# Expert gather and scatter on the GpSimd queue: index staging in one copy per group, and per-row-block interleaving of scatter-add with the gather two groups ahead

A Trainium2 kernel in raw Bass, reviewed for correctness before it was run.

## The reference

~~~python
import numpy as np
import jax
import jax.numpy as jnp
def _softmax(x, axis=-1):
    return jax.nn.softmax(x, axis=axis)
def _gelu(x):
    return jax.nn.gelu(x, approximate=True)
def _silu(x):
    return jax.nn.silu(x)
def _sigmoid(x):
    return jax.nn.sigmoid(x)
def _layernorm(x, axis=-1, eps=1e-05):
    m = jnp.mean(x, axis=axis, keepdims=True)
    v = jnp.var(x, axis=axis, keepdims=True)
    return (x - m) / jnp.sqrt(v + eps)
def _scatter_add(tgt, idx, src, axis=0):
    return tgt.at[idx].add(src)
def _segment_sum(src, seg, n):
    return jax.ops.segment_sum(src, seg, n)
kernel_name = 'mk_seq_postln_d2_jaxref_r8_fd3b53'
def setup_inputs(seed: int=0):
    np.random.seed(seed)
    _w = jnp.asarray
    def _L0_attn_setup():
        import jax, jax.numpy as jnp
        import numpy as np
        EPS = 1e-06
        key = jax.random.key(seed)
        kx, kw = jax.random.split(key)
        B, L, D = (4, 1024, 128)
        x = jax.random.normal(kx, (B, L, D), dtype=jnp.float32)
        W = jax.random.normal(kw, (D, 3 * D), dtype=jnp.float32) * 0.02
        return {'x': x, 'W': W}
    _L0_attn_in = _L0_attn_setup()
    def _L0_ffn_setup():
        import jax, jax.numpy as jnp
        import numpy as np
        E = 32
        K = 4
        H = 128
        I = 64
        B, S = (2, 256)
        T = B * S
        C = 128
        ROUTED_SCALE = 1.0
        def _silu_and_mul(gu):
            g, u = jnp.split(gu, 2, axis=-1)
            return jax.nn.silu(g) * u
        key = jax.random.key(seed)
        ks = jax.random.split(key, 6)
        s = 0.02
        return {'hidden_states': jax.random.normal(ks[0], (B, S, H), jnp.float32), 'gate_w': jax.random.normal(ks[1], (E, H), jnp.float32) * s, 'w_gate_up': jax.random.normal(ks[2], (E, H, 2 * I), jnp.float32) * s, 'w_down': jax.random.normal(ks[3], (E, I, H), jnp.float32) * s, 'shared_w_gate_up': jax.random.normal(ks[4], (H, 2 * I), jnp.float32) * s, 'shared_w_down': jax.random.normal(ks[5], (I, H), jnp.float32) * s}
    _L0_ffn_in = _L0_ffn_setup()
    def _L1_attn_setup():
        import jax, jax.numpy as jnp
        import numpy as np
        D_MODEL, D_STATE, D_CONV, EXPAND = (128, 16, 4, 2)
        D_INNER = EXPAND * D_MODEL
        BATCH, SEQ = (1, 512)
        def _selective_ssm(x, x_proj_w, dt_proj_w, dt_proj_b, A_log, D):
            xp = x @ x_proj_w.T
            dt_raw = xp[..., :1]
            B = xp[..., 1:D_STATE + 1]
            C = xp[..., D_STATE + 1:]
            dt = jax.nn.softplus(dt_raw @ dt_proj_w.T + dt_proj_b)
            A = -jnp.exp(A_log)
            dA = jnp.exp(jnp.einsum('bld,dn->bldn', dt, A))
            dBx = (dt * x)[..., None] * B[:, :, None, :]
            def step(h, inp):
                dA_t, dBx_t, C_t = inp
                h = dA_t * h + dBx_t
                y = jnp.einsum('bdn,bn->bd', h, C_t)
                return (h, y)
            h0 = jnp.zeros((x.shape[0], D_INNER, D_STATE), x.dtype)
            _, ys = jax.lax.scan(step, h0, (dA.transpose(1, 0, 2, 3), dBx.transpose(1, 0, 2, 3), C.transpose(1, 0, 2)))
            y = ys.transpose(1, 0, 2)
            return y + x * D
        key = jax.random.key(seed)
        ks = jax.random.split(key, 8)
        s_in = 1.0 / np.sqrt(D_MODEL)
        s_xi = 1.0 / np.sqrt(D_INNER)
        A_log = jnp.log(jnp.tile(jnp.arange(1, D_STATE + 1, dtype=jnp.float32)[None, :], (D_INNER, 1)))
        return {'x': jax.random.normal(ks[0], (BATCH, SEQ, D_MODEL), jnp.float32), 'in_proj_w': jax.random.normal(ks[1], (2 * D_INNER, D_MODEL), jnp.float32) * s_in, 'conv_w': jax.random.normal(ks[2], (D_INNER, 1, D_CONV), jnp.float32) * 0.5, 'conv_b': jnp.zeros((D_INNER,), jnp.float32), 'x_proj_w': jax.random.normal(ks[3], (2 * D_STATE + 1, D_INNER), jnp.float32) * s_xi, 'dt_proj_w': jax.random.normal(ks[4], (D_INNER, 1), jnp.float32), 'dt_proj_b': jax.random.normal(ks[5], (D_INNER,), jnp.float32) * 0.1, 'A_log': A_log, 'D': jnp.ones((D_INNER,), jnp.float32), 'out_proj_w': jax.random.normal(ks[6], (D_MODEL, D_INNER), jnp.float32) * s_xi}
    _L1_attn_in = _L1_attn_setup()
    def _L1_ffn_setup():
        import jax, jax.numpy as jnp
        import numpy as np
        from jax import lax
        D = 128
        H = 176
        E = 8
        K = 2
        ROUTER_SCALE = 1.0
        def _expert(x, w1, b1, w3, b3, w2, b2):
            h = jax.nn.silu((x @ w1 + b1) * (x @ w3 + b3))
            return h @ w2 + b2
        key = jax.random.key(seed)
        ks = jax.random.split(key, 16)
        s = 0.02
        inp = {'x': jax.random.normal(ks[0], (2, 256, D), dtype=jnp.float32), 'gate_w': jax.random.normal(ks[1], (E, D), dtype=jnp.float32) * s, 'gate_b': jax.random.normal(ks[2], (E,), dtype=jnp.float32) * s, 'w1': jax.random.normal(ks[3], (E, D, H), dtype=jnp.float32) * s, 'b1': jax.random.normal(ks[4], (E, H), dtype=jnp.float32) * s, 'w3': jax.random.normal(ks[5], (E, D, H), dtype=jnp.float32) * s, 'b3': jax.random.normal(ks[6], (E, H), dtype=jnp.float32) * s, 'w2': jax.random.normal(ks[7], (E, H, D), dtype=jnp.float32) * s, 'b2': jax.random.normal(ks[8], (E, D), dtype=jnp.float32) * s, 'sw1': jax.random.normal(ks[9], (D, H), dtype=jnp.float32) * s, 'sb1': jax.random.normal(ks[10], (H,), dtype=jnp.float32) * s, 'sw3': jax.random.normal(ks[11], (D, H), dtype=jnp.float32) * s, 'sb3': jax.random.normal(ks[12], (H,), dtype=jnp.float32) * s, 'sw2': jax.random.normal(ks[13], (H, D), dtype=jnp.float32) * s, 'sb2': jax.random.normal(ks[14], (D,), dtype=jnp.float32) * s}
        return inp
    _L1_ffn_in = _L1_ffn_setup()
    _d = {'L0_attn_x': _L0_attn_in['x'], 'L0_attn_W': _L0_attn_in['W'], 'L0_ffn_gate_w': _L0_ffn_in['gate_w'], 'L0_ffn_w_gate_up': _L0_ffn_in['w_gate_up'], 'L0_ffn_w_down': _L0_ffn_in['w_down'], 'L0_ffn_shared_w_gate_up': _L0_ffn_in['shared_w_gate_up'], 'L0_ffn_shared_w_down': _L0_ffn_in['shared_w_down'], 'L1_attn_in_proj_w': _L1_attn_in['in_proj_w'], 'L1_attn_conv_w': _L1_attn_in['conv_w'], 'L1_attn_conv_b': _L1_attn_in['conv_b'], 'L1_attn_x_proj_w': _L1_attn_in['x_proj_w'], 'L1_attn_dt_proj_w': _L1_attn_in['dt_proj_w'], 'L1_attn_dt_proj_b': _L1_attn_in['dt_proj_b'], 'L1_attn_A_log': _L1_attn_in['A_log'], 'L1_attn_D': _L1_attn_in['D'], 'L1_attn_out_proj_w': _L1_attn_in['out_proj_w'], 'L1_ffn_gate_w': _L1_ffn_in['gate_w'], 'L1_ffn_gate_b': _L1_ffn_in['gate_b'], 'L1_ffn_w1': _L1_ffn_in['w1'], 'L1_ffn_b1': _L1_ffn_in['b1'], 'L1_ffn_w3': _L1_ffn_in['w3'], 'L1_ffn_b3': _L1_ffn_in['b3'], 'L1_ffn_w2': _L1_ffn_in['w2'], 'L1_ffn_b2': _L1_ffn_in['b2'], 'L1_ffn_sw1': _L1_ffn_in['sw1'], 'L1_ffn_sb1': _L1_ffn_in['sb1'], 'L1_ffn_sw3': _L1_ffn_in['sw3'], 'L1_ffn_sb3': _L1_ffn_in['sb3'], 'L1_ffn_sw2': _L1_ffn_in['sw2'], 'L1_ffn_sb2': _L1_ffn_in['sb2']}
    _x0 = _d['L0_attn_x']
    _d['L0_attn_x'] = jax.random.normal(jax.random.fold_in(jax.random.key(seed), 1), (16, 512, 128), dtype=_x0.dtype)
    del _x0
    return _d
def reference(L0_attn_x, L0_attn_W, L0_ffn_gate_w, L0_ffn_w_gate_up, L0_ffn_w_down, L0_ffn_shared_w_gate_up, L0_ffn_shared_w_down, L1_attn_in_proj_w, L1_attn_conv_w, L1_attn_conv_b, L1_attn_x_proj_w, L1_attn_dt_proj_w, L1_attn_dt_proj_b, L1_attn_A_log, L1_attn_D, L1_attn_out_proj_w, L1_ffn_gate_w, L1_ffn_gate_b, L1_ffn_w1, L1_ffn_b1, L1_ffn_w3, L1_ffn_b3, L1_ffn_w2, L1_ffn_b2, L1_ffn_sw1, L1_ffn_sb1, L1_ffn_sw3, L1_ffn_sb3, L1_ffn_sw2, L1_ffn_sb2):
    def _L0_attn_ref(x, W):
        import jax, jax.numpy as jnp
        import numpy as np
        EPS = 1e-06
        D = x.shape[-1]
        qkv = x @ W
        q, k, v = jnp.split(qkv, 3, axis=-1)
        q = jax.nn.elu(q) + 1.0
        k = jax.nn.elu(k) + 1.0
        KV = jnp.einsum('bld,blh->bhd', k, v)
        k_sum = k.sum(axis=1)
        Z = 1.0 / (jnp.einsum('bld,bd->bl', q, k_sum) + EPS)
        V = jnp.einsum('bld,bhd,bl->blh', q, KV, Z)
        return V
    def _L0_ffn_ref(hidden_states, gate_w, w_gate_up, w_down, shared_w_gate_up, shared_w_down):
        import jax, jax.numpy as jnp
        import numpy as np
        E = 32
        K = 4
        H = 128
        I = 64
        B, S = (2, 256)
        T = B * S
        C = 128
        ROUTED_SCALE = 1.0
        def _silu_and_mul(gu):
            g, u = jnp.split(gu, 2, axis=-1)
            return jax.nn.silu(g) * u
        b, s, h = hidden_states.shape
        x = hidden_states.reshape(-1, h)
        t = x.shape[0]
        logits = x @ gate_w.T
        probs = jax.nn.softmax(logits, axis=-1)
        topk_w, topk_idx = jax.lax.top_k(probs, K)
        topk_w = topk_w / jnp.sum(topk_w, axis=-1, keepdims=True)
        topk_w = topk_w * ROUTED_SCALE
        e_flat = topk_idx.reshape(-1)
        w_flat = topk_w.reshape(-1)
        t_flat = jnp.repeat(jnp.arange(t), K)
        order = jnp.argsort(e_flat)
        e_s, w_s, t_s = (e_flat[order], w_flat[order], t_flat[order])
        counts = jax.ops.segment_sum(jnp.ones_like(e_s), e_s, num_segments=E)
        starts = jnp.cumsum(counts) - counts
        pos = jnp.arange(t * K) - starts[e_s]
        slot = jnp.minimum(pos, C)
        buf = jnp.zeros((E, C + 1, h), x.dtype).at[e_s, slot].set(x[t_s])
        gu = jnp.einsum('ech,ehi->eci', buf[:, :C], w_gate_up)
        expert_out = jnp.einsum('eci,eih->ech', _silu_and_mul(gu), w_down)
        expert_out = jnp.pad(expert_out, ((0, 0), (0, 1), (0, 0)))
        gate = jnp.where(pos < C, w_s, 0.0)[:, None]
        routed = jnp.zeros_like(x).at[t_s].add(expert_out[e_s, slot] * gate)
        shared = _silu_and_mul(x @ shared_w_gate_up) @ shared_w_down
        return (routed + shared).reshape(b, s, h)
    def _L1_attn_ref(x, in_proj_w, conv_w, conv_b, x_proj_w, dt_proj_w, dt_proj_b, A_log, D, out_proj_w):
        import jax, jax.numpy as jnp
        import numpy as np
        D_MODEL, D_STATE, D_CONV, EXPAND = (128, 16, 4, 2)
        D_INNER = EXPAND * D_MODEL
        BATCH, SEQ = (1, 512)
        def _selective_ssm(x, x_proj_w, dt_proj_w, dt_proj_b, A_log, D):
            xp = x @ x_proj_w.T
            dt_raw = xp[..., :1]
            B = xp[..., 1:D_STATE + 1]
            C = xp[..., D_STATE + 1:]
            dt = jax.nn.softplus(dt_raw @ dt_proj_w.T + dt_proj_b)
            A = -jnp.exp(A_log)
            dA = jnp.exp(jnp.einsum('bld,dn->bldn', dt, A))
            dBx = (dt * x)[..., None] * B[:, :, None, :]
            def step(h, inp):
                dA_t, dBx_t, C_t = inp
                h = dA_t * h + dBx_t
                y = jnp.einsum('bdn,bn->bd', h, C_t)
                return (h, y)
            h0 = jnp.zeros((x.shape[0], D_INNER, D_STATE), x.dtype)
            _, ys = jax.lax.scan(step, h0, (dA.transpose(1, 0, 2, 3), dBx.transpose(1, 0, 2, 3), C.transpose(1, 0, 2)))
            y = ys.transpose(1, 0, 2)
            return y + x * D
        xz = x @ in_proj_w.T
        xi, z = jnp.split(xz, 2, axis=-1)
        xc = jax.lax.conv_general_dilated(xi.transpose(0, 2, 1), conv_w, window_strides=(1,), padding=[(D_CONV - 1, 0)], feature_group_count=D_INNER, dimension_numbers=('NCH', 'OIH', 'NCH'))
        xc = (xc + conv_b[None, :, None]).transpose(0, 2, 1)
        xc = jax.nn.silu(xc)
        y = _selective_ssm(xc, x_proj_w, dt_proj_w, dt_proj_b, A_log, D)
        y = y * jax.nn.silu(z)
        return y @ out_proj_w.T
    def _L1_ffn_ref(x, gate_w, gate_b, w1, b1, w3, b3, w2, b2, sw1, sb1, sw3, sb3, sw2, sb2):
        import jax, jax.numpy as jnp
        import numpy as np
        from jax import lax
        D = 128
        H = 176
        E = 8
        K = 2
        ROUTER_SCALE = 1.0
        def _expert(x, w1, b1, w3, b3, w2, b2):
            h = jax.nn.silu((x @ w1 + b1) * (x @ w3 + b3))
            return h @ w2 + b2
        shape = x.shape
        xf = x.reshape(-1, D)
        T = xf.shape[0]
        scores = jax.nn.softmax(xf @ gate_w.T, axis=-1)
        biased = scores + gate_b
        _, idx = lax.top_k(biased, K)
        w = jnp.take_along_axis(scores, idx, axis=-1) * ROUTER_SCALE
        rw = jnp.zeros((T, E), dtype=xf.dtype).at[jnp.arange(T)[:, None], idx].add(w)
        h = jax.nn.silu((jnp.einsum('td,edh->teh', xf, w1) + b1) * (jnp.einsum('td,edh->teh', xf, w3) + b3))
        oe = jnp.einsum('teh,ehd->ted', h, w2) + b2
        y = jnp.einsum('te,ted->td', rw, oe)
        z = _expert(xf, sw1, sb1, sw3, sb3, sw2, sb2)
        return (y + z).reshape(shape)
    x = L0_attn_x
    x = _layernorm(x + _L0_attn_ref(x, L0_attn_W), axis=-1)
    x = _layernorm(x + _L0_ffn_ref(x, L0_ffn_gate_w, L0_ffn_w_gate_up, L0_ffn_w_down, L0_ffn_shared_w_gate_up, L0_ffn_shared_w_down), axis=-1)
    x = _layernorm(x + _L1_attn_ref(x, L1_attn_in_proj_w, L1_attn_conv_w, L1_attn_conv_b, L1_attn_x_proj_w, L1_attn_dt_proj_w, L1_attn_dt_proj_b, L1_attn_A_log, L1_attn_D, L1_attn_out_proj_w), axis=-1)
    x = _layernorm(x + _L1_ffn_ref(x, L1_ffn_gate_w, L1_ffn_gate_b, L1_ffn_w1, L1_ffn_b1, L1_ffn_w3, L1_ffn_b3, L1_ffn_w2, L1_ffn_b2, L1_ffn_sw1, L1_ffn_sb1, L1_ffn_sw3, L1_ffn_sb3, L1_ffn_sw2, L1_ffn_sb2), axis=-1)
    return x
_drawn_inputs = setup_inputs
def setup_inputs(seed=0):
    import zlib
    import numpy as np
    out = dict(_drawn_inputs(seed))
    spreads = {'L1_attn_conv_b': (0.0, 0.1), 'L1_attn_D': (1.0, 0.2)}
    factors = {'L0_attn_W': 4.126,
     'L0_ffn_gate_w': 8.0,
     'L0_ffn_w_gate_up': 8.0,
     'L0_ffn_w_down': 8.0,
     'L0_ffn_shared_w_gate_up': 8.0,
     'L0_ffn_shared_w_down': 8.0,
     'L1_ffn_gate_w': 8.0,
     'L1_ffn_gate_b': 8.0,
     'L1_ffn_w1': 8.0,
     'L1_ffn_b1': 8.0,
     'L1_ffn_w3': 8.0,
     'L1_ffn_b3': 8.0,
     'L1_ffn_w2': 8.0,
     'L1_ffn_b2': 28.448,
     'L1_ffn_sw1': 8.0,
     'L1_ffn_sb1': 8.0,
     'L1_ffn_sw3': 8.0,
     'L1_ffn_sb3': 8.0,
     'L1_ffn_sw2': 8.0,
     'L1_ffn_sb2': 15.786}
    for name, (base, spread) in spreads.items():
        noise = np.random.default_rng([zlib.crc32(name.encode()), seed]).standard_normal(out[name].shape)
        drawn = base * np.exp(spread * noise) if base else spread * noise
        out[name] = jnp.asarray(drawn.astype(out[name].dtype))
    for name, factor in factors.items():
        out[name] = (out[name] * factor).astype(out[name].dtype)
    return out
~~~

## The kernel before

This version passed the check below.

Parts that the change does not touch are left out, as marked.

~~~python
from contextlib import ExitStack
import concourse.bass as bass
from concourse import mybir
F32 = mybir.dt.float32
BF16 = mybir.dt.bfloat16
U32 = mybir.dt.uint32
ALU = mybir.AluOpType
ACT = mybir.ActivationFunctionType
AX = mybir.AxisListType
P = 128
NB, SEQ, D = 16, 512, 128
DCONV = 4
TOK = NB * SEQ
TT = SEQ // P
E0, TOPK, CAP, I0 = 32, 4, 128, 64
XGW = D + E0
NSEG = 4
N_EARLY = 5 + NSEG
N_CONST = N_EARLY + 13
SEG = TOK // NSEG
DI, NH, NS = 256, 2, 16
NXP = 1 + 2 * NS
E1, H1 = 8, 176
SH_CH = 2
RT_CH = E1 * H1 // P
NCH = SH_CH + RT_CH
LN_EPS = 1e-5
Z_EPS = 1e-6
EG = 4
PAIRS = (3, 10, 12)
NADD = NS - len(PAIRS)
EARLY = ("Wkv", "Wq", "sgu", "gw0", "sd")
M0 = 5
TAIL = NCH - (NS - M0)
# ... lines 35 to 47 left out
def schedule(eng, iteration):
    q = lambda b: Seq(0, b) if 0 <= b < NB else None
    for i in range(-1, 2):
        iteration(q(i + 1), q(i), q(i - 1), None, q(i + 2))
    with eng.Fori(0, NB // 2 - 2) as j:
        for i in (2, 3):
# ... lines 54 to 56 left out
def build(nc, t, out):
    ctx = ExitStack()
    with ctx:
        def sb(name, shape, dt=F32):
            return ctx.enter_context(nc.sbuf_tensor(name, shape, dt))
        def sem(name):
            return ctx.enter_context(nc.semaphore(name))
        xg_d = nc.dram_tensor("xg_rows", (TOK + P, XGW), F32).ap()
        r_d = nc.dram_tensor("resid_rows", (TOK + P, D), F32).ap()
        mask_d = nc.dram_tensor("mask_by_expert", (E0, TOK), F32).ap()
        cand_d = nc.dram_tensor("candidates", (NSEG, E0, P), F32).ap()
        bank01 = ctx.enter_context(nc.psum_tensor("bank01", [P, 2, 512], F32))
        bank = {n: ctx.enter_context(nc.psum_tensor(f"bank{n}", [P, 512], F32)) for n in range(2, 8)}
# ... lines 70 to 81 left out
        W_ALL = 16 * (len(wt) - len(EARLY) + 3)
        with ExitStack() as early:
            def eb(name, shape, dt=F32):
                return early.enter_context(nc.sbuf_tensor(name, shape, dt))
# ... lines 86 to 128 left out
            idxf = eb("idxf", [E0, P])
            idx = eb("idx", [P, E0], U32)
            xe = [eb(f"xe{p}", [P, EG, XGW]) for p in range(2)]
            ixg = [eb(f"ixg{p}", [P, EG], U32) for p in range(2)]
            ixs = [eb(f"ixs{p}", [P, EG], U32) for p in range(2)]
            xeT = eb("xeT", [P, EG, P])
            te = eb("te", [P, EG, I0])
# ... lines 136 to 138 left out
            ge = eb("ge", [P, EG])
            ye = [eb(f"ye{p}", [P, EG, D]) for p in range(2)]
        rin = sb("rin", [P, TT, D])
        x2 = [sb(f"x2_{p}", [P, TT, D]) for p in range(2)]
# ... lines 143 to 220 left out
        te_rdy, se_rdy, ae_rdy, aeT_mm, aeT_rdy = sem("te_rdy"), sem("se_rdy"), sem("ae_rdy"), sem("aeT_mm"), sem("aeT_rdy")
        dn_mm, ge_rdy, ye_rdy, added = sem("dn_mm"), sem("ge_rdy"), sem("ye_rdy"), sem("added")
        ld_r, f_ve, f_rs = sem("ld_r"), sem("f_ve"), sem("f_rs")
        x2_rdy, x2T_mm, x2T_rdy, cv_mm, bs_rdy = sem("x2_rdy"), sem("x2T_mm"), sem("x2T_rdy"), sem("cv_mm"), sem("bs_rdy")
# ... lines 225 to 239 left out
        ofin_rdy, st_o = sem("ofin_rdy"), sem("st_o")
        zc_rdy, xpf_rdy, ixg_rdy, ixs_rdy = sem("zc_rdy"), sem("xpf_rdy"), sem("ixg_rdy"), sem("ixs_rdy")
        pair_rdy, w_early, rwf_rdy, settled, b2_mm, taken, idxd_rdy, a_neg = sem("pair_rdy"), sem("w_early"), sem("rwf_rdy"), sem("settled"), sem("b2_mm"), sem("taken"), sem("idxd_rdy"), sem("a_neg")
        route0, route1 = sem("route0"), sem("route1")
        ldx, st_xg, xe_got = [ldx0, ldx1], [st_xg0, st_xg1], [xe_got0, xe_got1]
        def settle(eng):
            eng.sem_inc(settled, 1)
        block = ctx.enter_context(nc.Block())
# ... lines 248 to 258 left out
        def _(sp):
            for n in EARLY:
                sp.dma_start(wt[n][:], t[n]).then_inc(w_early, 16)
            def load_x(s):
                for read, count in ((pre_rdy, s.at(TT, -TT)), (q_mm, s.at(1, -1))):
                    need(sp, read, count)
                    settle(sp)
                sp.dma_start(xt[s.par][:, :, :], t["x"][bass.ds(s.at(SEQ), SEQ), :].rearrange("(t p) d -> p t d", p=P)
                             ).then_inc(ldx[s.par], 16)
                sp.dma_start(xT[s.par][:, :], t["xT"][:, bass.ds(s.at(SEQ), SEQ)]).then_inc(ldx[s.par], 16)
            def store_routed(s):
                sp.wait_ge(resid_rdy, s.at(1, 1))
                sp.dma_start(r_d[bass.ds(s.at(SEQ), SEQ), :].rearrange("(t p) d -> p t d", p=P), resid[:, :, :]
                             ).then_inc(st_r, 16)
                sp.wait_ge(maskT_rdy, s.at(1, 1))
                settle(sp)
                sp.dma_start(mask_d[:, bass.ds(s.at(SEQ), SEQ)], maskT[:, :]).then_inc(st_m, 16)
                sp.wait_ge(route0, s.at(15, 15))
                sp.dma_start(xg_d[bass.ds(s.at(SEQ), SEQ), :].rearrange("(t p) d -> p t d", p=P), xg[s.par][:, :, :]
                             ).then_inc(st_xg[s.par], 16)
            load_x(Seq(0, 0))
# ... lines 280 to 285 left out
            sp.wait_ge(dve_init, 1)
            sp.dma_start(xg_d[TOK:TOK + P, :], zero[:, :]).then_inc(zeros_stored, 16)
            sp.dma_start(r_d[TOK:TOK + P, :], zero[:, 0:D]).then_inc(zeros_stored, 16)
            load_x(Seq(0, 1))
            with sp.Fori(0, NB // 2 - 1) as j:
# ... lines 291 to 293 left out
            store_routed(Seq(0, NB - 2))
            store_routed(Seq(0, NB - 1))
            sp.wait_ge(st_m, NB * 16)
            for k in range(NSEG):
                sp.dma_start(val[k * E0:(k + 1) * E0, :], mask_d[:, k * SEG:(k + 1) * SEG]).then_inc(seg_loaded, 16)
            sp.wait_ge(cand_rdy, CAP // 8)
            sp.dma_start(cand_d.rearrange("s e c -> (s e) c"), cand[:, :]).then_inc(cand_stored, 16)
            sp.wait_ge(cand_stored, 16)
            sp.dma_start(cval[:, :].rearrange("e (s c) -> e s c", s=NSEG), cand_d.rearrange("s e c -> e s c")
                         ).then_inc(cand_loaded, 16)
            def load_r(s):
                need(sp, x2_rdy, s.at(TT))
                sp.dma_start(rin[:, :, :], r_d[bass.ds(s.at(SEQ), SEQ), :].rearrange("(t p) d -> p t d", p=P)
                             ).then_inc(ld_r, 16)
            def store_out(s):
                sp.wait_ge(ofin_rdy, s.at(TT, TT))
                sp.dma_start(out[bass.ds(s.at(SEQ), SEQ), :].rearrange("(t p) d -> p t d", p=P), ofin[:, :, :]
                             ).then_inc(st_o, 16)
            sp.wait_ge(added, E0 * 16)
            load_r(Seq(0, 0))
            load_r(Seq(0, 1))
            load_r(Seq(0, 2))
            with sp.Fori(0, NB // 2 - 2) as j:
                for i in (2, 3):
                    load_r(Seq(j, i + 1))
                    store_out(Seq(j, i - 2))
            load_r(Seq(0, NB - 1))
            for b in range(NB - 4, NB):
                store_out(Seq(0, b))
            sp.wait_ge(st_o, NB * 16)
        @block.gpsimd
        def _(gp):
            made = [0]
            def make(ins):
                made[0] += 1
                ins.then_inc(const_rdy, 1)
                gp.wait_ge(const_rdy, made[0])
            make(gp.memset(ident[:, :], 0.0))
            make(gp.affine_select(out=ident[:, :], in_=ident[:, :], compare_op=ALU.not_equal, fill=1.0, base=0,
                                  pattern=[[-1, P]], channel_multiplier=1))
            make(gp.memset(neghalf[:, :], -0.5))
            make(gp.iota(iota_e[:, :], [[1, E0]], base=0, channel_multiplier=0, allow_small_or_imprecise_dtypes=True))
            make(gp.iota(slot_no[:, :], [[1, P]], base=0, channel_multiplier=0, allow_small_or_imprecise_dtypes=True))
            for k in range(NSEG):
                make(gp.iota(rev[k * E0:(k + 1) * E0, :], [[-1, SEG]], base=TOK - k * SEG, channel_multiplier=0,
                             allow_small_or_imprecise_dtypes=True))
            def rsqrt(dst, src, s, ready, done):
                gp.wait_ge(ready, s.at(9, 9))
                gp.tensor_tensor(dst[:, :], src[:, :], neghalf[:, :], ALU.pow).then_inc(done, 1)
            rsqrt(rstd, ve, Seq(0, 0), ve_rdy, rstd_rdy)
            with gp.Fori(0, NB // 2 - 1) as j:
                for i in (1, 2):
                    rsqrt(rstd, ve, Seq(j, i), ve_rdy, rstd_rdy)
            rsqrt(rstd, ve, Seq(0, NB - 1), ve_rdy, rstd_rdy)
            for part in range(3):
                rows = sel_rw[32 * part:32 * part + 32, :, :]
                make(gp.memset(rows, 1.0))
                make(gp.affine_select(out=rows, in_=rows, compare_op=ALU.is_ge, fill=0.0, base=0,
                                      pattern=[[P, RT_CH], [1, P]], channel_multiplier=-H1))
                make(gp.affine_select(out=rows, in_=rows, compare_op=ALU.is_ge, fill=0.0, base=H1 - 1,
                                      pattern=[[-P, RT_CH], [-1, P]], channel_multiplier=H1))
            make(gp.memset(sel_bc[:, :, :], 0.0))
            for part in range(3):
                make(gp.affine_select(out=sel_bc[:, :, :], in_=sel_bc[:, :, :], compare_op=ALU.not_equal, fill=1.0,
                                      base=-part * NXP, pattern=[[-1, NXP], [0, P]], channel_multiplier=1))
            gp.wait_ge(idx_rdy, 1)
            for q in (0, 1):
                gp.wait_ge(st_xg[q], NB // 2 * 16)
            gp.wait_ge(st_r, NB * 16)
            gp.wait_ge(zeros_stored, 32)
            def gather(s):
                need(gp, ye_rdy, s.at(1, -1))
                for k in range(EG):
                    gp.tensor_copy(ixg[s.par][:, k:k + 1], idx[:, bass.ds(s.at(EG, k), 1)]).then_inc(ixg_rdy, 1)
                gp.wait_ge(ixg_rdy, s.at(EG, EG))
                settle(gp)
                for k in range(EG):
                    gp.indirect_dma_start(xe[s.par][:, k, :], None, xg_d[:, :], bass.IndirectOffsetOnAxis(ixg[s.par][:, k:k + 1], 0)
                                          ).then_inc(xe_got[s.par], 16)
            def scatter(s):
                gp.wait_ge(ye_rdy, s.at(1, 1))
                for k in range(EG):
                    gp.tensor_copy(ixs[s.par][:, k:k + 1], idx[:, bass.ds(s.at(EG, k), 1)]).then_inc(ixs_rdy, 1)
                gp.wait_ge(ixs_rdy, s.at(EG, EG))
                for k in range(EG):
                    need(gp, added, s.at(EG * 16, k * 16))
                    settle(gp)
                    gp.indirect_dma_start(r_d[:, :], bass.IndirectOffsetOnAxis(ixs[s.par][:, k:k + 1], 0), ye[s.par][:, k, :], None,
                                          compute_op=ALU.add).then_inc(added, 16)
            gather(Seq(0, 0))
            gather(Seq(0, 1))
            with gp.Fori(0, E0 // EG // 2 - 1) as j:
                for i in (0, 1):
                    scatter(Seq(j, i))
                    gather(Seq(j, i + 2))
            scatter(Seq(0, E0 // EG - 2))
            scatter(Seq(0, E0 // EG - 1))
            def split_gates(s):
                part = [rwp[:, :, 32 * k:32 * k + E1 + 1] for k in range(3)]
                gp.wait_ge(rwf_rdy, s.at(5, 1))
                need(gp, rwT_mm, s.at(1))
                settle(gp)
                gp.tensor_copy(part[0], rw[:, :, :]).then_inc(rwf_rdy, 1)
                gp.wait_ge(rwf_rdy, s.at(5, 2))
                gp.tensor_tensor(rwr[:, :, :], rw[:, :, :], part[0], ALU.subtract).then_inc(rwf_rdy, 1)
                gp.wait_ge(rwf_rdy, s.at(5, 3))
                settle(gp)
                gp.tensor_copy(part[1], rwr[:, :, :]).then_inc(rwf_rdy, 1)
                gp.wait_ge(rwf_rdy, s.at(5, 4))
                gp.tensor_tensor(part[2], rwr[:, :, :], part[1], ALU.subtract).then_inc(rwf_rdy, 1)
            def spread_u(s, n):
                if n == 0:
                    gp.wait_ge(u_rdy, s.at(1, 1))
                gp.wait_ge(bs_rdy, s.at(NS, n + 1))
                need(gp, scan_rdy, s.at(NS, n - 1))
                gp.tensor_tensor(dbx[n % 2][:, :, :], u[s.par][:, :, :],
                                 bs[n % 2][:, :].rearrange("p (h t) -> p h t", h=1).to_broadcast([P, NH, SEQ]), ALU.mult
                                 ).then_inc(dbx_rdy, 1)
            def iteration(f, s, m, o, ahead):
                for n in range(NS):
                    if s and n < NS - 1:
                        spread_u(s, n + 1)
                    if f and n == NS - 1:
                        spread_u(f, 0)
                    if m and n == 0:
                        gp.wait_ge(yd_rdy, m.at(NH, NH))
                        need(gp, op_mm, m.at(1))
                        gp.tensor_tensor(y2[:, :, :], yd[:, :, :], zs[m.par][:, :, :], ALU.mult).then_inc(y2_rdy, 1)
                    if m and n == 2:
                        rsqrt(rs2, ve2, m, m_ve, m_rs)
                    if m and n == M0 + 1:
                        split_gates(m)
                    if o and n == TAIL + 2:
                        rsqrt(rs3, ve3, o, o_ve, o_rs)
                    if f and n == NS - 2:
                        gp.wait_ge(dt_rdy, f.at(1, 1))
                        need(gp, dbx_rdy, f.at(NS, -NS))
                        gp.tensor_tensor(u[f.par][:, :, :], dt_[f.par][:, :, :], xc[f.par][:, :, :], ALU.mult).then_inc(u_rdy, 1)
                    if ahead and n == NS - 1:
                        rsqrt(rs1, ve1, ahead, f_ve, f_rs)
            gp.wait_ge(added, E0 * 16)
            rsqrt(rs1, ve1, Seq(0, 0), f_ve, f_rs)
            schedule(gp, iteration)
        @block.scalar
        def _(act):
            def stage1(a, r):
                if a:
                    act.wait_ge(kv_mm, a.at(1, 1))
                    need(act, kf_rdy, a.at(1))
                    act.activation(ek[:, :, :], kv_ps[:, :, 0:D], ACT.Exp).then_inc(ek_rdy, 1)
                    need(act, kva_mm, a.at(1))
                    act.activation(vext[:, :, 0:D], kv_ps[:, :, D:2 * D], ACT.Copy).then_inc(v_rdy, 1)
                    act.wait_ge(q_mm, a.at(1, 1))
                    need(act, qf_rdy, a.at(1))
                    act.activation(eq[:, :], q_ps[:, :], ACT.Exp).then_inc(eq_rdy, 1)
                if r:
                    act.wait_ge(t_mm, r.at(1, 1))
                    need(act, gu_mm, r.at(1))
                    act.activation(x1T[:, :], t_ps[:, :], ACT.Copy).then_inc(x1T_rdy, 1)
                if r:
                    act.wait_ge(l_mm, r.at(1, 1))
                    need(act, route0, r.at(15))
                    act.activation(lg[:, :, :], t_ps[:, 0:TT * E0].rearrange("p (t e) -> p t e", t=TT), ACT.Copy
                                   ).then_inc(lg_rdy, 1)
                    act.wait_ge(gu_mm, r.at(1, 1))
                    need(act, sg_rdy, r.at(1))
                    act.activation(tg[:, :], g_ps[0:I0, :], ACT.Tanh).then_inc(tg_rdy, 1)
# ... lines 461 to 464 left out
                if r:
# ... lines 466 to 470 left out
                    act.activation(maskT[:, :], kva_ps[0:E0, :], ACT.Copy).then_inc(maskT_rdy, 1)
            stage1(Seq(0, 0), None)
            with act.Fori(0, NB // 2 - 1) as j:
                for i in (1, 2):
                    stage1(Seq(j, i), Seq(j, i - 1))
            stage1(Seq(0, NB - 1), Seq(0, NB - 2))
            stage1(None, Seq(0, NB - 1))
            act.wait_ge(w_loaded, W_ALL)
            act.activation(aneg[:, :, :], wt["alog"][:, :, :], ACT.Exp).then_inc(a_exp, 1)
            def group(s):
                act.wait_ge(xeT_mm, s.at(1, 1))
                need(act, gu_e, s.at(1))
# ... lines 483 to 489 left out
            with act.Fori(0, E0 // EG // 2) as j:
                for i in (0, 1):
                    group(Seq(j, i))
            def front(s, n):
                if n == 3:
# ... lines 495 to 553 left out
            def experts_a(s, n):
# ... lines 555 to 564 left out
                if n == M0 + 2:
                    act.wait_ge(rwT_mm, s.at(1, 1))
                    act.activation(rwT[s.par][:, :], pa_ps[0:96, :], ACT.Copy)
                    act.activation(rwTb[s.par][:, :], pa_ps[0:96, :], ACT.Copy).then_inc(rwT_rdy, 1)
            def iteration(f, s, m, o, ahead):
                for n in range(NS):
                    c = n - M0
# ... lines 572 to 589 left out
                    if f:
                        front(f, n)
            act.wait_ge(added, E0 * 16)
            act.wait_ge(half_rdy, 6 + DCONV)
            act.wait_ge(a_neg, 1)
            schedule(act, iteration)
        @block.tensor
        def _(pe):
# ... lines 598 to 603 left out
            def stage1(a, r):
# ... lines 605 to 640 left out
                if r:
# ... lines 642 to 650 left out
                    last.then_inc(mt_mm, 1)
            stage1(Seq(0, 0), None)
            with pe.Fori(0, NB // 2 - 1) as j:
                for i in (1, 2):
                    stage1(Seq(j, i), Seq(j, i - 1))
            stage1(Seq(0, NB - 1), Seq(0, NB - 2))
            stage1(None, Seq(0, NB - 1))
            pe.wait_ge(w_loaded, W_ALL)
            pe.wait_ge(idxf_rdy, 1)
            pe.transpose(bank[6][:, 0:E0], idxf[:, :], ident[0:E0, 0:E0]).then_inc(idx_mm, 1)
            def group(s):
                pe.wait_ge(xe_got[s.par], s.half(16 * EG, 16 * EG))
                need(pe, xeT_rdy, s.at(1))
                for k in range(EG):
                    last = pe.transpose(bank[2][:, tile(k)], xe[s.par][:, k, 0:D], ident[:, :])
                last.then_inc(xeT_mm, 1)
                pe.wait_ge(xeT_rdy, s.at(1, 1))
                need(pe, ae_rdy, s.at(1))
                for k in range(EG):
                    last = mm(bank[3][:, tile(k)], xeT[:, k, :], wgu[:, bass.ds(s.at(EG, k), 1), :], start=True, stop=True)
                last.then_inc(gu_e, 1)
                pe.wait_ge(ae_rdy, s.at(1, 1))
                need(pe, aeT_rdy, s.at(1))
                settle(pe)
                for k in range(EG):
                    last = pe.transpose(bank[4][0:I0, tile(k)], ae[:, k, :], ident[:, :])
                last.then_inc(aeT_mm, 1)
                pe.wait_ge(aeT_rdy, s.at(1, 1))
                need(pe, ye_rdy, s.at(1))
                for k in range(EG):
                    last = mm(bank[5][:, tile(k)], aeT[:, k, :], wd[:, bass.ds(s.at(EG, k), 1), :], start=True, stop=True)
                last.then_inc(dn_mm, 1)
            with pe.Fori(0, E0 // EG // 2) as j:
                for i in (0, 1):
                    group(Seq(j, i))
            held = {"a": None, "v": None}
            def turn(bank_, sem_, value):
                k = "a" if bank_ is pa_ps else "v"
# ... lines 689 to 747 left out
            def hidden(s, c):
                if c == 0:
                    pe.wait_ge(x3T_rdy, s.at(1, 1))
                pe.wait_ge(ha_rdy, s.at(NCH, c)) if c else None
                k = rows_of(c)
                mm(h1_ps[0:k, :], wt["w1"][:, c, 0:k], x3T[:, :], start=True, stop=True).then_inc(h1_mm, 1)
                pe.wait_ge(hg_rdy, s.at(NCH, c)) if c else None
                mm(h3_ps[0:k, :], wt["w3"][:, c, 0:k], x3T[:, :], start=True, stop=True).then_inc(h3_mm, 1)
            def spread_w(s, c):
# ... lines 757 to 809 left out
            def sums(q, c, lo, hi):
                if lo - 2 * bool(lo) <= c - 2 < hi - 2 * (hi < NCH):
                    down(q, c - 2)
                if c - 2 == NCH - 1:
                    biases(q)
            def iteration(f, s, m, o, ahead):
                if o:
                    held["v"] = (hh_rdy, o.at(RT_CH, NS - M0 - 1 - SH_CH))
                if s:
                    held["a"] = (bs_rdy, s.at(NS, 2))
                for n in range(NS):
# ... lines 821 to 850 left out
                    if m and n == 1:
                        out_proj(m)
            pe.wait_ge(added, E0 * 16)
            pe.wait_ge(const_rdy, N_CONST)
            pe.wait_ge(half_rdy, 6 + DCONV)
            schedule(pe, iteration)
        @block.vector
        def _(dve):
# ... lines 859 to 863 left out
            def halve(*weights):
                for w in weights:
                    ts(w, w, 0.5, None, ALU.mult).then_inc(half_rdy, 1)
            dve.wait_ge(w_early, 16 * len(EARLY))
            halve(wt["sgu"][:, 0:I0])
            dve.wait_ge(const_rdy, N_EARLY)
            def stats_of(src, st, m, v, s, done):
                for k in range(TT):
                    dve.bn_stats(st[:, k, :], src[:, k, :]).then_inc(done, 1)
                dve.wait_ge(done, s.at(9, 4))
                settle(dve)
                for k in range(TT):
                    dve.bn_aggr(m[:, k, :], st[:, k, :]).then_inc(done, 1)
                dve.wait_ge(done, s.at(9, 8))
                ts(v[:, :], m[:, :, 1], LN_EPS, None, ALU.add).then_inc(done, 1)
            def normalise(dst, src, m, r, s, ready, done):
                dve.wait_ge(ready, s.at(1, 1))
                for k in range(TT):
                    ts(dst[:, k, 0:D], src[:, k, :], m[:, k, 0:1], r[:, k:k + 1], ALU.subtract, ALU.mult).then_inc(done, 1)
            def one_hot(dst, index, k, width):
                a = iota_e[:, 0:width].rearrange("p (a b e) -> p a b e", a=1, b=1)
                b = index[:, :, 0:k].rearrange("p t (k e) -> p t k e", e=1)
                return tt(dst[:, :, :, :], a.to_broadcast([P, TT, k, width]), b.to_broadcast([P, TT, k, width]), ALU.is_equal)
            def col(a, width):
                return a[:, :].rearrange("p (t e) -> p t e", e=1).to_broadcast([P, TT, width])
            def stage1(a, r):
                if a:
                    dve.wait_ge(v_rdy, a.at(1, 1))
                    ts(rk[:, :, :], kv_ps[:, :, 0:D], 0.0, 1.0, ALU.max, ALU.add).then_inc(rk_rdy, 1)
                    dve.wait_ge(eq_rdy, a.at(1, 1))
                    ts(rq[:, :], q_ps[:, :], 0.0, 1.0, ALU.max, ALU.add).then_inc(rq_rdy, 1)
                    dve.wait_ge(rk_rdy, a.at(1, 1))
                    need(dve, kva_mm, a.at(1))
# ... lines 897 to 900 left out
                if r:
                    dve.wait_ge(lg_rdy, r.at(1, 1))
                    settle(dve)
                    for k in range(TT):
                        dve.max(top[:, k, :], lg[:, k, :]).then_inc(route0, 1)
# ... lines 906 to 909 left out
                    dve.wait_ge(tg_rdy, r.at(1, 1))
                    stt(sg[:, :], tg[:, :], 1.0, g_ps[0:I0, :], ALU.add, ALU.mult).then_inc(sg_rdy, 1)
                    dve.wait_ge(route0, r.at(15, 9))
                    one_hot(hot, topi, TOPK, E0).then_inc(route0, 1)
# ... lines 914 to 917 left out
                    need(dve, mt_mm, r.at(1))
                    dve.tensor_reduce(mask[:, :, :], hot[:, :, :, :].rearrange("p t k e -> p t e k"), AX.X, ALU.add
                                      ).then_inc(route0, 1)
                if a:
                    dve.wait_ge(o_mm, a.at(1, 1))
                    ts(den[:, :], o_ps[:, :, D], Z_EPS, None, ALU.add).then_inc(den_rdy, 1)
                    dve.wait_ge(den_rdy, a.at(1, 1))
                    dve.reciprocal(rz[:, :], den[:, :]).then_inc(rz_rdy, 1)
# ... lines 926 to 929 left out
                if a:
                    dve.wait_ge(rz_rdy, a.at(1, 1))
                    dve.wait_ge(ldx[a.par], a.half(32, 32))
                    for k in range(TT):
                        stt(pre[:, k, :], o_ps[:, k, 0:D], rz[:, k:k + 1], xt[a.par][:, k, :], ALU.mult, ALU.add
                            ).then_inc(pre_rdy, 1)
                    dve.wait_ge(pre_rdy, a.at(TT, TT))
                    stats_of(pre, stats, mv, ve, a, ve_rdy)
                if r:
                    dve.wait_ge(route0, r.at(15, 12))
                    dve.tensor_reduce(gs[:, :], gm[:, :, :], AX.X, ALU.add).then_inc(route0, 1)
                    dve.wait_ge(route0, r.at(15, 13))
                    dve.reciprocal(gr[:, :], gs[:, :]).then_inc(route0, 1)
# ... lines 943 to 945 left out
                    need(dve, st_r, r.at(16))
                    tt(resid[:, :, :], blk4(d_ps), xg[r.par][:, :, 0:D], ALU.add).then_inc(resid_rdy, 1)
                if a:
                    need(dve, st_xg[a.par], a.half(16))
                    need(dve, t_mm, a.at(1, -1))
                    normalise(xg[a.par], pre, mv, rstd, a, rstd_rdy, x1_rdy)
            stage1(Seq(0, 0), None)
            with dve.Fori(0, NB // 2 - 1) as j:
                for i in (1, 2):
                    stage1(Seq(j, i), Seq(j, i - 1))
            stage1(Seq(0, NB - 1), Seq(0, NB - 2))
            stage1(None, Seq(0, NB - 1))
            def take(src, dst, got):
                for c in range(CAP // 8):
                    got_c = dst[:, c * 8:(c + 1) * 8]
                    if c:
                        dve.wait_ge(taken, take_n[0])
# ... lines 963 to 977 left out
            dve.wait_ge(idxd_rdy, 1)
            ts(idxf[:, :], idxf[:, :], float(TOK), None, ALU.add).then_inc(idxf_rdy, 1)
            dve.wait_ge(idx_mm, 1)
            dve.tensor_copy(idx[:, :], bank[6][:, 0:E0]).then_inc(idx_rdy, 1)
            def group(s):
                dve.wait_ge(te_rdy, s.at(1, 1))
                stt(se[:, :, :], te[:, :, :], 1.0, blk4(bank[3])[:, :, 0:I0], ALU.add, ALU.mult).then_inc(se_rdy, 1)
                dve.wait_ge(xe_got[s.par], s.half(16 * EG, 16 * EG))
                need(dve, ye_rdy, s.at(1))
                for k in range(EG):
                    dve.tensor_copy(ge[:, k:k + 1], xe[s.par][:, k, bass.ds(s.at(EG, D + k), 1)]).then_inc(ge_rdy, 1)
                dve.wait_ge(se_rdy, s.at(1, 1))
                need(dve, aeT_mm, s.at(1))
                stt(ae[:, :, :], se[:, :, :], 0.5, blk4(bank[3])[:, :, I0:2 * I0], ALU.mult, ALU.mult).then_inc(ae_rdy, 1)
                dve.wait_ge(dn_mm, s.at(1, 1))
                dve.wait_ge(ge_rdy, s.at(EG, EG))
                need(dve, added, s.at(16 * EG, -16 * EG))
                tt(ye[s.par][:, :, :], blk4(bank[5]), ge[:, :].rearrange("p (k e) -> p k e", e=1).to_broadcast([P, EG, D]),
                   ALU.mult).then_inc(ye_rdy, 1)
            dve.wait_ge(w_loaded, W_ALL)
            halve(wt["inp"][:, DI:2 * DI], convw[:, :, :], wt["convb"][:, :], wt["w1"][:, :, :], wt["b1"][:, :])
# ... lines 999 to 1001 left out
            dve.wait_ge(a_exp, 1)
            ts(aneg[:, :, :], aneg[:, :, :], -1.0, None, ALU.mult).then_inc(a_neg, 1)
            group(Seq(0, 0))
            group(Seq(0, 1))
            with dve.Fori(1, E0 // EG // 2) as j:
                for i in (0, 1):
                    group(Seq(j, i))
            def front(s, n):
                if n == 2:
                    need(dve, x3p_rdy, s.at(1, -1))
                    normalise(x2[s.par], rin, mv1, rs1, s, f_rs, x2_rdy)
                if n in (8, 10):
                    h = (n - 8) // 2
                    dve.wait_ge(zc_rdy, s.at(NH, h + 1))
                    need(dve, y2_rdy, s.at(1, -1))
                    stt(zs[s.par][:, h, :], tz[:, h, :], 1.0, zc[:, h, :], ALU.add, ALU.mult).then_inc(zs_rdy, 1)
                if n == 7:
                    dve.wait_ge(cv_rdy, s.at(NH, NH))
                    need(dve, yd_rdy, s.at(NH, -NH))
                    stt(xc[s.par][:, :, :], tc[:, :, :], 1.0, cv[:, :, :], ALU.add, ALU.mult).then_inc(xc_rdy, 1)
                if n == 9:
                    part = [xpp[:, :, k * NXP:(k + 1) * NXP] for k in range(3)]
# ... lines 1024 to 1035 left out
            def softplus(s):
                dve.wait_ge(dtl_rdy, s.at(1, 1))
                need(dve, da_rdy, s.at(NS * NH, -NS * NH))
                need(dve, u_rdy, s.at(1, -1))
                stt(dt_[s.par][:, :, :], dtp[:, :, :], 0.0, dta[:, :, :], ALU.max, ALU.add).then_inc(dt_rdy, 1)
            over_h = lambda b: b[:, :].rearrange("p (h t) -> p h t", h=1).to_broadcast([P, NH, SEQ])
            flat = lambda a: a[:, :, :].rearrange("p h t -> p (h t)")
            def gate(s, c):
                k = rows_of(c)
                dve.wait_ge(ha_rdy, s.at(NCH, c + 1))
                dve.wait_ge(h3_mm, s.at(NCH, c + 1))
                stt(hg[c % 2][0:k, :], h3_ps[0:k, :], wt["b3"][0:k, c:c + 1], ha[0:k, :], ALU.add, ALU.mult).then_inc(hg_rdy, 1)
            def silu(s, c):
                k = rows_of(c)
                dve.wait_ge(ht_rdy, s.at(NCH, c + 1))
                if c in (2, 3):
                    dve.wait_ge(dn_done, s.at(NCH, c - 1))
                stt(hs[c % 2][0:k, :], ht[c % 2][0:k, :], 1.0, hg[c % 2][0:k, :], ALU.add, ALU.mult).then_inc(hs_rdy, 1)
            def weigh(s, c):
                dve.wait_ge(hs_rdy, s.at(NCH, c + 1))
# ... lines 1056 to 1058 left out
            def experts(s, n):
                if n == 0:
                    dve.wait_ge(y_mm, s.at(NADD, NADD))
                    need(dve, y2_rdy, s.at(1))
                    for h in range(NH):
                        stt(yd[:, h, :], xc[s.par][:, h, :], wt["dskip"][:, h:h + 1], y_ps[:, h, :], ALU.mult, ALU.add
                            ).then_inc(yd_rdy, 1)
                if n == 2:
                    dve.wait_ge(op_mm, s.at(1, 1))
                    tt(x3p[:, :, :], blk4(pv_ps), x2[s.par][:, :, :], ALU.add).then_inc(x3p_rdy, 1)
                    dve.wait_ge(x3p_rdy, s.at(1, 1))
                    stats_of(x3p, st2, mv2, ve2, s, m_ve)
# ... lines 1071 to 1077 left out
                if n == M0 + 1:
                    dve.wait_ge(l1e_rdy, s.at(1, 1))
                    dve.tensor_reduce(l1z[:, :], l1e[:, :, :], AX.X, ALU.add).then_inc(route1, 1)
                    dve.wait_ge(route1, s.at(16, 3))
                    dve.reciprocal(l1r[:, :], l1z[:, :]).then_inc(route1, 1)
# ... lines 1083 to 1085 left out
                    tt(bi1[:, :, :], sc1[:, :, :], wt["gb1"][:, :].rearrange("p (t e) -> p t e", t=1).to_broadcast([P, TT, E1]),
                       ALU.add).then_inc(route1, 1)
                    dve.wait_ge(route1, s.at(16, 6))
                    settle(dve)
                    for k in range(TT):
                        dve.max(tp1[:, k, :], bi1[:, k, :]).then_inc(route1, 1)
                    dve.wait_ge(route1, s.at(16, 10))
                    settle(dve)
                    for k in range(TT):
                        dve.max_index(ti1[:, k, :], tp1[:, k, :], bi1[:, k, :]).then_inc(route1, 1)
                    dve.wait_ge(route1, s.at(16, 14))
                    one_hot(ho1, ti1, 2, E1).then_inc(route1, 1)
                    dve.wait_ge(route1, s.at(16, 15))
                    tt(hm1[:, :, :], ho1[:, :, 0, :], ho1[:, :, 1, :], ALU.add).then_inc(route1, 1)
                    dve.wait_ge(route1, s.at(16, 16))
                    need(dve, rwf_rdy, s.at(5))
                    tt(rw[:, :, 0:E1], sc1[:, :, :], hm1[:, :, :], ALU.mult).then_inc(rwf_rdy, 1)
            def tail(s, n):
                if n == TAIL + 2:
                    dve.wait_ge(b2_mm, s.at(1, 1))
                    tt(of[:, :, :], blk4(fo_ps), x3[s.par][:, :, :], ALU.add).then_inc(of_rdy, 1)
                    dve.wait_ge(of_rdy, s.at(1, 1))
                    stats_of(of, st3, mv3, ve3, s, o_ve)
                if n == TAIL + 3:
                    need(dve, st_o, s.at(16))
                    normalise(ofin, of, mv3, rs3, s, o_rs, ofin_rdy)
            def iteration(f, s, m, o, ahead):
                for n in range(NS):
                    c = n - M0
                    co = NS + n - M0
                    if s:
                        dve.wait_ge(dbx_rdy, s.at(NS, n + 1))
                        dve.wait_ge(da_rdy, s.at(NS * NH, NH * (n + 1)))
                        need(dve, prod_rdy, s.at(NS, n - 1))
                        dve.tensor_tensor_scan(flat(hst[n % 2]), flat(dA[n % 2]), flat(dbx[n % 2]), 0.0, ALU.mult, ALU.add
                                               ).then_inc(scan_rdy, 1)
                    if m and c >= 1:
# ... lines 1123 to 1135 left out
                    if s and n - 1 in PAIRS:
                        dve.wait_ge(prod_rdy, s.at(NS, n + 1))
                        tt(prod[n % 2][:, :, :], prod[0][:, :, :], prod[1][:, :, :], ALU.add).then_inc(pair_rdy, 1)
                    if o and co < NCH:
                        gate(o, co)
# ... lines 1141 to 1150 left out
                    if f:
                        front(f, n)
                    if ahead and n == NS - 1:
                        stats_ahead(ahead)
            dve.wait_ge(added, E0 * 16)
            dve.memset(rw[:, :, E1:E1 + 1], 1.0)
            dve.memset(rwp[:, :, :], 0.0)
# ... lines 1158 to 1164 left out
def kernel(**inputs):
# ... lines 1166 to 1179 left out
    W = g["L0_attn_W"]
    xp = g["L1_attn_x_proj_w"]
    w2 = np.concatenate([g["L1_ffn_sw2"], np.zeros((SH_CH * P - H1, D), np.float32), g["L1_ffn_w2"].reshape(-1, D)], 0)
    t = {
        "x": x, "xT": c(x.T), "Wq": c(W[:, :D]), "Wkv": c(W[:, D:]), "gw0": c(g["L0_ffn_gate_w"].T),
        "wgu": c(np.moveaxis(g["L0_ffn_w_gate_up"], 0, 1)), "wd": c(np.moveaxis(g["L0_ffn_w_down"], 0, 1)),
        "sgu": g["L0_ffn_shared_w_gate_up"], "sd": g["L0_ffn_shared_w_down"],
        "inp": c(g["L1_attn_in_proj_w"].T), "convw": c(np.broadcast_to(g["L1_attn_conv_w"][:, 0].T[None], (P, DCONV, DI))), "convb": halves(g["L1_attn_conv_b"]),
        "xpw": halves(xp.T),
        "dtw": halves(g["L1_attn_dt_proj_w"][:, 0]), "dtb": halves(g["L1_attn_dt_proj_b"]),
# ... lines 1190 to 1194 left out
        "b2x": c(np.tile(np.concatenate([g["L1_ffn_b2"], g["L1_ffn_sb2"][None], np.zeros((31 - E1, D), np.float32)], 0), (3, 1))),
# ... lines 1196 to 1198 left out
    ins = {n: nc.dram_tensor(f"in_{n}", a.shape, F32, kind="ExternalInput").ap() for n, a in t.items()}
    out = nc.dram_tensor("out_dram", (TOK, D), F32, kind="ExternalOutput").ap()
# ... lines 1201 to 1204 left out
~~~

## The change

The change shortens the GpSimd side of the routed-expert phase. Each group's four index columns are now staged with one four-column copy instead of four single-column copies, and the copies are hoisted above the wait for the group's expert output. Once that output is ready, each scatter-add into the residual rows is followed at once by one gather for the group two ahead, so the gathers fill the time in which the next scatter waits for the previous one to land.

~~~diff
--- before.py
+++ after.py
@@ -360,35 +360,40 @@
             for q in (0, 1):
                 gp.wait_ge(st_xg[q], NB // 2 * 16)
             gp.wait_ge(st_r, NB * 16)
             gp.wait_ge(zeros_stored, 32)
-            def gather(s):
-                need(gp, ye_rdy, s.at(1, -1))
-                for k in range(EG):
-                    gp.tensor_copy(ixg[s.par][:, k:k + 1], idx[:, bass.ds(s.at(EG, k), 1)]).then_inc(ixg_rdy, 1)
-                gp.wait_ge(ixg_rdy, s.at(EG, EG))
+            def take_indices(dst, s, done):
+                gp.tensor_copy(dst[s.par][:, :], idx[:, bass.ds(s.at(EG), EG)]).then_inc(done, 1)
+            def gather(s, k):
+                gp.indirect_dma_start(xe[s.par][:, k, :], None, xg_d[:, :], bass.IndirectOffsetOnAxis(ixg[s.par][:, k:k + 1], 0)
+                                      ).then_inc(xe_got[s.par], 16)
+            def scatter(s, k):
+                need(gp, added, s.at(EG * 16, k * 16))
+                settle(gp)
+                gp.indirect_dma_start(r_d[:, :], bass.IndirectOffsetOnAxis(ixs[s.par][:, k:k + 1], 0), ye[s.par][:, k, :], None,
+                                      compute_op=ALU.add).then_inc(added, 16)
+            def group(s, ahead):
+                take_indices(ixs, s, ixs_rdy)
+                if ahead:
+                    take_indices(ixg, ahead, ixg_rdy)
+                    gp.wait_ge(ixg_rdy, ahead.at(1, 1))
+                gp.wait_ge(ixs_rdy, s.at(1, 1))
+                gp.wait_ge(ye_rdy, s.at(1, 1))
                 settle(gp)
                 for k in range(EG):
-                    gp.indirect_dma_start(xe[s.par][:, k, :], None, xg_d[:, :], bass.IndirectOffsetOnAxis(ixg[s.par][:, k:k + 1], 0)
-                                          ).then_inc(xe_got[s.par], 16)
-            def scatter(s):
-                gp.wait_ge(ye_rdy, s.at(1, 1))
+                    scatter(s, k)
+                    if ahead:
+                        gather(ahead, k)
+            for i in (0, 1):
+                take_indices(ixg, Seq(0, i), ixg_rdy)
+                gp.wait_ge(ixg_rdy, i + 1)
                 for k in range(EG):
-                    gp.tensor_copy(ixs[s.par][:, k:k + 1], idx[:, bass.ds(s.at(EG, k), 1)]).then_inc(ixs_rdy, 1)
-                gp.wait_ge(ixs_rdy, s.at(EG, EG))
-                for k in range(EG):
-                    need(gp, added, s.at(EG * 16, k * 16))
-                    settle(gp)
-                    gp.indirect_dma_start(r_d[:, :], bass.IndirectOffsetOnAxis(ixs[s.par][:, k:k + 1], 0), ye[s.par][:, k, :], None,
-                                          compute_op=ALU.add).then_inc(added, 16)
-            gather(Seq(0, 0))
-            gather(Seq(0, 1))
+                    gather(Seq(0, i), k)
             with gp.Fori(0, E0 // EG // 2 - 1) as j:
                 for i in (0, 1):
-                    scatter(Seq(j, i))
-                    gather(Seq(j, i + 2))
-            scatter(Seq(0, E0 // EG - 2))
-            scatter(Seq(0, E0 // EG - 1))
+                    group(Seq(j, i), Seq(j, i + 2))
+            group(Seq(0, E0 // EG - 2), None)
+            group(Seq(0, E0 // EG - 1), None)
             def split_gates(s):
                 part = [rwp[:, :, 32 * k:32 * k + E1 + 1] for k in range(3)]
                 gp.wait_ge(rwf_rdy, s.at(5, 1))
                 need(gp, rwT_mm, s.at(1))
~~~

## The check

The check is the build for the chip, then a run in the instruction-level simulator with its race detector on. The run must end, and the outputs must be finite and agree with the reference within bounds. The ways it can end:

A. it passes
B. a data race: two accesses to the same memory (SBUF, PSUM or DRAM) that nothing orders, a PSUM bank conflict among them
C. a semaphore race: a wait that different increments can meet, or an increment or clear that is not ordered with a wait and can change what the wait sees
D. deadlock or hang: instructions wait on each other for ever, whether the build finds the cycle, the simulator stops, or the run times out
E. NaN or inf turns up in an output or on the way
F. wrong values: finite, but they differ from the reference by more than the check allows
G. a read of memory that was never written or still holds another tile's data, or an access out of bounds
H. the build refuses the kernel: no space, an operand or instruction that the hardware rules do not allow, or a check of the builder such as low-precision accumulation
I. the chip stops the program with an error

## The review, before the run

Below, g is the group number (0 to 7), and `s.at(n, m)` is read as n·g + m.

**Counts.** `ixg_rdy` gets 1 and 2 in the prologue, where the waits are `i + 1`. It then gets one per `group` with `ahead`. Group 0 makes it 3, and `ahead.at(1, 1)` for g = 2 is 3. `ixs_rdy` reaches g + 1 in group g, which matches `s.at(1, 1)`. Both semaphores are raised only by GpSimd. `Fori(0, 3)` covers groups 0 to 5 with `ahead` 2 to 7, and groups 6 and 7 follow. There are 32 gathers and 32 scatters, so the final `added >= E0 * 16` still holds.

**Shapes.** `idx[:, bass.ds(s.at(EG), EG)]` ends at columns 28 to 31 of 32. It is U32 [P, 4] into U32 [P, 4], with values small enough to be exact. Safe.

**`xe`.** Gather g+2 overwrites `xe[par]` after `gp.wait_ge(ye_rdy, s.at(1, 1))`. `ye` of g follows `dn_mm`, `ge_rdy` and `xe_got`, so both the PE transposes and the DVE gate copies are finished. Safe.

**`ye` and `r_d`.** Scatters remain serial through `need(gp, added, s.at(EG * 16, k * 16))`. DVE still waits for `added` before it reuses `ye`. Gathers touch `xg_d`, scatters touch `r_d`. Safe.

**`ixs`.** The copy for g is now ahead of the `ye_rdy` wait, so the old protection is gone. Group g−1 has already waited for `added >= 64(g−1)` before its first scatter. That covers all four scatters of g−2, the last readers of this buffer. Safe.

**`ixg`: the weakest place.** `take_indices(ixg, ahead, ixg_rdy)` for g+2 writes the buffer whose columns are the offsets of gather g. In group 0, before any scatter is issued: The completion of gather g is carried only by `xe_got[par]`, which GpSimd never waits on. GpSimd learns of it through `ye_rdy >= g+1`. The old `gather` had that wait, `need(gp, ye_rdy, s.at(1, -1))`, before its copies. The new code has it after the copy.

- Group 0: the prologue issues gathers 0 and 1, waiting only for `ixg_rdy` 1 and 2. Then `ixs[0]` is copied, and `ixg[0]` is overwritten with columns 8 to 11. Nothing has waited for any gather to complete.
- Group g ≥ 1: GpSimd has seen `ye_rdy >= g`, which proves gather g−1 and not gather g.

The double buffer does not help, because g and g+2 share a parity. If the offset operand belongs to the DMA until its semaphore fires, this is an unordered write against a read.

The counterargument is that a GpSimd DMA builds its descriptors on the Q7 cores (the Trainium skill, "DMA: Bandwidth & Descriptors"), so offsets may be consumed at issue. In that case the later copy's completion through `ixg_rdy` would order the two. The kernel itself, however, keeps a second copy of the same indices in `ixs` rather than reusing `ixg` for the scatter. That suits a model in which offsets stay live while the transfer is in flight.

**`settle`.** The prologue gathers no longer have `settle(gp)` between the wait and the DMA. Elsewhere several DMAs follow one wait without it, for example the `val` loads after `st_m`. Probably harmless.

**Deadlock.** Group g waits for `ye_rdy` g+1, which needs gather g, issued two groups earlier or in the prologue. DVE needs scatter g−2, already issued. There is no cycle.

**Reuse of the early region.** Later tensors start after `added >= 512`. The last scatter follows `ye_rdy` 8, hence every gather. Safe.

**Numerics.** Indices, order of accumulation and arithmetic are unchanged.

Chances: A 0.34, B 0.56, C 0.02, D 0.02, E 0.01, F 0.02, G 0.01, H 0.02, I 0.00.

Forecast: B

## The result

The version failed with a data race.

~~~text
RaceCondition: Single-core race (core 0)
WRITE(ixg0) without proper synchronization with prior op READ(ixg0) that updates xe_got0 to 16, but this WRITE only waited on xe_got0 >= 0.
Prior Instruction I-351 :  PL DMACopy out=[dt.float32@xe0_set:[[640, 128], [1, 160]]] in=[dt.float32@xg_rows_set:[[160, 8320], [1, 160]], dt.uint32@ixg0_set:[[4, 128], [1, 1]], R[Pool_last_index_349]] queue=qPoolDynamic mode=Copy oob_is_err=True cce_op=AluOpType.bypass single_packet=False ant_dge_precooked=False  update:S[xe_got0]+=16
Current Instruction I-387 :  PL TensorCopy out=[dt.uint32@ixg0_set:[[4, 128], [1, 4]]] in=[dt.uint32@idx_set:R[Pool_tmp_392][[32, 128], [1, 4]]]  update:S[ixg_rdy]++1
~~~

## The repair

A later version passed the same check. Against the failing version:

~~~diff
--- before.py
+++ after.py
@@ -366,24 +366,25 @@
             def gather(s, k):
                 gp.indirect_dma_start(xe[s.par][:, k, :], None, xg_d[:, :], bass.IndirectOffsetOnAxis(ixg[s.par][:, k:k + 1], 0)
                                       ).then_inc(xe_got[s.par], 16)
             def scatter(s, k):
                 need(gp, added, s.at(EG * 16, k * 16))
                 settle(gp)
                 gp.indirect_dma_start(r_d[:, :], bass.IndirectOffsetOnAxis(ixs[s.par][:, k:k + 1], 0), ye[s.par][:, k, :], None,
                                       compute_op=ALU.add).then_inc(added, 16)
             def group(s, ahead):
+                gp.wait_ge(ye_rdy, s.at(1, 1))
+                settle(gp)
                 take_indices(ixs, s, ixs_rdy)
                 if ahead:
                     take_indices(ixg, ahead, ixg_rdy)
                     gp.wait_ge(ixg_rdy, ahead.at(1, 1))
                 gp.wait_ge(ixs_rdy, s.at(1, 1))
-                gp.wait_ge(ye_rdy, s.at(1, 1))
                 settle(gp)
                 for k in range(EG):
                     scatter(s, k)
                     if ahead:
                         gather(ahead, k)
             for i in (0, 1):
                 take_indices(ixg, Seq(0, i), ixg_rdy)
                 gp.wait_ge(ixg_rdy, i + 1)
                 for k in range(EG):
~~~

## Which parts matter

Each of these was run through the same check:

- only the part of the repair at lines 375 to 375 (from `take_indices(ixs, s, ixs_rdy)`) of the failing version: passed the check
- only the part of the repair at lines 380 to 380 (from `gp.wait_ge(ye_rdy, s.at(1, 1))`) of the failing version: failed with a data race, as before

## Why

**The fault.** One line at the top of `group` causes it: `take_indices(ixg, ahead, ixg_rdy)`. It now runs before `gp.wait_ge(ye_rdy, s.at(1, 1))`. It overwrites an offset buffer that an earlier gather still names as an operand.

`ixg` has two buffers, chosen by parity, so group g and group g+2 share one. Gather g reads `ixg[s.par][:, k:k + 1]` and reports completion only through `xe_got`. GpSimd never waits on `xe_got` itself. PE and DVE do, before they read the group's `xe`, and DVE raises `ye_rdy` afterwards. For GpSimd, `ye_rdy >= g+1` is therefore the proof that gather g has finished.

The version before had this proof. Its `gather` for group g+2 began with `need(gp, ye_rdy, s.at(1, -1))`, which is (g+2) − 1 = g+1, and `scatter` for group g had already waited for the same value. The change moved the copy ahead of the only wait that was left.

**How the message comes about.**

- `xe_got0` is raised only by even-parity gathers. The one that takes it to 16 is the first of these, `gather(Seq(0, 0), 0)` in the prologue. That is the prior `DMACopy`.
- The prologue's only waits are on `ixg_rdy`, for 1 and then 2.
- The current `TensorCopy` reads `idx` at a register offset, which fits the loop. The first even write there is j = 0, i = 0: the copy for group 2 into `ixg0`.
- At that point GpSimd has waited for no expert output. What it knows of `xe_got0` is 0, which is the message's `only waited on xe_got0 >= 0`.

At the copy in group g, GpSimd has seen `ye_rdy >= g`, which proves gather g−1.

**The repair.** It adds `gp.wait_ge(ye_rdy, s.at(1, 1))` and `settle(gp)` above both copies. When group g copies the offsets for g+2, `ye_rdy` has reached g+1, so all four column gathers of group g have landed. This orders the overwrite after the read and is a cure, not a way to quiet the check. Its price is that the index copies no longer run ahead of the expert output.

The runs of parts decide the rest. The added pair alone passed. Removing the later `gp.wait_ge(ye_rdy, s.at(1, 1))` alone failed as before. With the added pair in place, that removal only drops a wait for a value already met.

**What is not settled.** The wait and the added `settle(gp)` were not run apart, so no run shows whether the `settle` is needed. The `ixs` copy also moved below the wait. Leaving it above and guarding only the `ixg` copy looks possible by the count of `added`, but was not run.

## On a chip

Nothing shown settles this, because no page or line says when an indirect gather has finished reading its offset column. The Trainium skill ("DMA: Bandwidth & Descriptors") says Q7 cores generate the descriptors of a GpSimd DMA; if the offsets are consumed there in queue order, the later waits on `ixg_rdy` may already order the overwrite. If they are read later, gather 0 could fetch rows chosen for group 2 and the result would be wrong.

## The review in hindsight

The forecast was right, and so were the place and the mechanism. The deciding step was to ask which semaphore carries the completion of a gather and whether GpSimd had waited on anything that follows from it: "The completion of gather g is carried only by `xe_got[par]`, which GpSimd never waits on." It then counted group 0 from the prologue, "Nothing has waited for any gather to complete", and this is the pair that the tool reports.

The review left open whether the checker treats offsets as held until the DMA's semaphore fires, and kept 0.34 for a pass. Its support for B, the separate `ixs` copy, was indirect. The wait `need(gp, ye_rdy, s.at(1, -1))` that the old `gather` placed before its copies was a further sign, and the review did quote it. The doubt about the prologue gathers without `settle(gp)` was rightly called probably harmless: the repaired version still has them that way and passed.

## What to carry to other kernels

When index or offset staging is hoisted above a wait, list every operand of the DMAs that used the buffer before. The offset column of an indirect DMA is read by that DMA and needs the same completion proof as its data. Two buffers chosen by parity protect nothing by themselves: work out which value of which semaphore proves that the transfer two groups back has finished, and check that the overwriting engine has waited for it, first trip included. A wait that appears to guard one buffer, here `ye_rdy` for `ye`, may also be the only guard of another.
